# A change to a kernel

A Trainium2 kernel in raw Bass. Each change is traced through the code before it is run; then its result is given, and at the end why.

## The inputs

From the reference program:

~~~python
kernel_name = 'mk_adaln_d2_jaxref_r8_81fc1e'
~~~

The reference program's inputs, by name, type and shape:

~~~text
L0_attn_x: float32 [8, 512, 128]
L0_attn_w_qkv: float32 [3072, 128]
L0_attn_w_out: float32 [128, 1024]
L0_ffn_Wr: float32 [128, 8]
L0_ffn_W1: float32 [8, 128, 512]
L0_ffn_b1: float32 [8, 512]
L0_ffn_W2: float32 [8, 512, 128]
L0_ffn_b2: float32 [8, 128]
L0_c: float32 [8, 128]
L0_wmod: float32 [128, 768]
L1_attn_Wqkv: float32 [384, 128]
L1_attn_Wo: float32 [128, 128]
L1_ffn_w_gate: float32 [352, 128]
L1_ffn_w_up: float32 [352, 128]
L1_ffn_w_down: float32 [128, 352]
L1_c: float32 [8, 128]
L1_wmod: float32 [128, 768]
~~~

## The kernel

This version passes the check below. Parts that the changes do not touch are left out, as marked.

~~~python
from contextlib import ExitStack
import numpy as np
import concourse.bass as bass
from concourse import mybir
F32 = mybir.dt.float32
BF16 = mybir.dt.bfloat16
U32 = mybir.dt.uint32
I32 = mybir.dt.int32
ALU = mybir.AluOpType
ACT = mybir.ActivationFunctionType
AX = mybir.AxisListType
P = 128
C = 128
B, T = 8, 512
TILES = T // P
NT = B * TILES
H0, D = 16, 64
QUADS = H0 // 4
PAIRS = H0 // 2
WIN = 32
HALF = P // 2
KW = WIN + HALF
UNITS = QUADS * TILES
PIECES = 6
# ... lines 25 to 35 left out
MODS = 6
SA, CA, GA, SB, CB, GB = range(MODS)
# ... lines 38 to 42 left out
K_ID, K_COS, K_SIN, K_MASK, K_TRI = 0, 128, 640, 1152, 1152 + 2 * 2 * KW
# ... lines 44 to 48 left out
def wait(engine, sem, value):
    if not (isinstance(value, int) and value <= 0):
        engine.wait_ge(sem, value)
# ... lines 52 to 54 left out
    def turn(self, b, first=0):
# ... lines 56 to 60 left out
def constants():
    t = np.zeros((P, K_END), np.float32)
    t[:, K_ID:K_ID + P] = np.eye(P, dtype=np.float32)
    half = D // 2
# ... lines 65 to 71 left out
    for first in range(2):
        m = np.where(seen & ((k >= 0) | (np.arange(P)[:, None] >= HALF)) if first else seen, 0.0, NEG).astype(np.float32)
        t[:, K_MASK + first * 2 * KW:K_MASK + (first + 1) * 2 * KW] = np.tile(m, (1, 2))
# ... lines 75 to 82 left out
def phase_setup(nc, k):
    with ExitStack() as ctx:
# ... lines 85 to 91 left out
        ps = ctx.enter_context(nc.psum_tensor("ps_setup", [P, 4, 4, P], F32))
# ... lines 93 to 98 left out
        for g in range(2):
            groups.append(([wo_nat[:, 4 * g + i, :] for i in range(4)],
                           k.woT[:, 4 * g:4 * g + 4, :].rearrange("p a b -> p (a b)"), 1.0, ld_w1))
# ... lines 102 to 107 left out
        mod = Modulation(nc, k, ctx, 0, [ctx.enter_context(nc.psum_tensor(f"ps_mod{i}", [P, 512], F32)) for i in range(2)])
# ... lines 109 to 125 left out
        def _(pe):
# ... lines 127 to 129 left out
            for n, (sources, _, _, load) in enumerate(groups):
# ... lines 131 to 133 left out
                for i, s in enumerate(sources):
                    rows = s.shape[0]
                    last = nc.tensor.transpose(ps[:, n % 4, i, 0:rows], s, k.ident[0:rows, 0:rows])
# ... lines 137 to 140 left out
        def _(act):
            act.dma_start(k.wr[:, :], k.in_Wr).then_inc(ld_moe, 16)
            act.dma_start(k.b2[:, :, :], k.in_b2.unsqueeze(0).to_broadcast([P, E0, C])).then_inc(ld_moe, 16)
# ... lines 144 to 148 left out
        def _(dve):
# ... lines 150 to 152 left out
            nc.vector.tensor_copy(k.ident_bf[:, :], k.ident).then_inc(dve_stats, 1)
# ... lines 154 to 164 left out
            for n in range(1, len(groups), 2):
                dve.wait_ge(pe_group, n + 1)
                nc.vector.tensor_scalar(groups[n][1], source(n), groups[n][2], None, ALU.mult).then_inc(dve_copied, 1)
class Modulation:
# ... lines 169 to 182 left out
    def spread(self, sp):
# ... lines 184 to 187 left out
        wide = lambda j, bs: dram[bs, j * C:(j + 1) * C].unsqueeze(0).to_broadcast([P, bs.stop - bs.start, C])
        for j in (SA, CA):
            sp.dma_start(self.out[:, j, 0:1, :], wide(j, slice(0, 1))).then_inc(k.mod_first[self.layer], 16)
        for j in (SA, CA, GA, SB, CB, GB):
            bs = slice(1 if j in (SA, CA) else 0, B)
            sp.dma_start(self.out[:, j, bs, :], wide(j, bs)).then_inc(k.mod_rest[self.layer], 16)
    def turn(self, pe):
        pe.wait_ge(self.chain, 3)
        self.nc.tensor.transpose(self.banks[1][:, 0:B], self.si[:, :], self.k.ident[0:B, 0:B]).then_inc(self.multiplied, 1)
    def multiply(self, pe):
        nc, half = self.nc, 4 * C
# ... lines 199 to 201 left out
    def scalar(self, act):
        act.wait_ge(self.ld, 32)
        self.nc.scalar.activation(self.ex[:, :], self.c[:, :], ACT.Exp, scale=-1.0).then_inc(self.exped, 1)
    def link(self, dve, ins):
        ins.then_inc(self.chain, 1)
        self.n += 1
        dve.wait_ge(self.chain, self.n)
    def silu(self, dve):
        v, link = self.nc.vector, lambda ins: self.link(dve, ins)
        dve.wait_ge(self.exped, 1)
        link(v.tensor_scalar(self.ex[:, :], self.ex[:, :], 1.0, None, ALU.add))
        link(v.reciprocal(self.ex[:, :], self.ex[:, :]))
        link(v.tensor_tensor(self.si[:, :], self.ex[:, :], self.c[:, :], ALU.mult))
    def finish(self, dve):
        v, link = self.nc.vector, lambda ins: self.link(dve, ins)
# ... lines 217 to 219 left out
        col = lambda j: self.rows[:, j * C:(j + 1) * C]
        link(v.tensor_copy(self.rows[:, 0:4 * C], self.banks[0][0:B, :]))
        link(v.tensor_copy(self.rows[:, 4 * C:MODS * C], self.banks[1][0:B, 0:2 * C]))
        for j in (CA, CB):
            link(v.tensor_scalar(col(j), col(j), 1.0, None, ALU.add))
        for j in (GA, GB):
            link(v.tensor_scalar(self.sgn[:, :], col(j), 0.0, 2.0, ALU.is_ge, ALU.mult))
            link(v.tensor_scalar(self.sgn[:, :], self.sgn[:, :], -1.0, None, ALU.add))
            link(v.tensor_tensor(self.mag[:, :], self.sgn[:, :], col(j), ALU.mult))
            gate = v.scalar_tensor_tensor(out=col(j), in0=self.mag[:, :], scalar=0.25, in1=self.sgn[:, :], op0=ALU.max, op1=ALU.mult)
            if j == GA:
                link(gate)
        gate.then_inc(self.rows_ready, 1)
class Norm:
    def __init__(self, nc, k, ctx, name, by_sequence=False):
# ... lines 235 to 239 left out
    def finish(self, dve, own):
# ... lines 241 to 245 left out
        own.mark(v.tensor_scalar(mean, mean, 0.5, None, ALU.mult))
        own.mark(v.scalar_tensor_tensor(out=self.diff[:, :], in0=self.diff[:, :], scalar=0.25, in1=self.diff[:, :],
                                          op0=ALU.mult, op1=ALU.mult))
        dve.wait_ge(own.sem, own.mark(v.tensor_scalar(self.veps[:, :], self.veps[:, :], 1.0 / C, LN_EPS, ALU.mult, ALU.add)))
        v.tensor_tensor(self.veps[:, :], self.veps[:, :], self.diff[:, :], ALU.add).then_inc(self.var_ready, 1)
    def finish_one(self, dve, own, b):
# ... lines 252 to 258 left out
        own.mark(v.tensor_scalar(mean, mean, 0.5, None, ALU.mult))
        own.mark(v.scalar_tensor_tensor(out=diff, in0=diff, scalar=0.25, in1=diff, op0=ALU.mult, op1=ALU.mult))
        dve.wait_ge(own.sem, own.mark(v.tensor_scalar(veps, veps, 1.0 / C, LN_EPS, ALU.mult, ALU.add)))
# ... lines 262 to 274 left out
    def normalise(self, dve, own, b, out):
# ... lines 276 to 281 left out
        for t in range(TILES):
            last = self.nc.vector.tensor_scalar(out[:, t, :], k.x[:, b, t, :], mean[:, b, t:t + 1],
                                                rstd[:, b, t:t + 1], ALU.subtract, ALU.mult)
# ... lines 285 to 287 left out
    def modulate(self, dve, own, b, out, scale, shift):
        dve.wait_ge(own.sem, own.mark(self.normalise(dve, own, b, out)))
        wide = lambda j: self.k.mod[:, j, b, :].unsqueeze(1).to_broadcast([P, TILES, C])
        dve.wait_ge(own.sem, own.mark(self.nc.vector.tensor_tensor(out, out, wide(scale), ALU.mult)))
        return self.nc.vector.tensor_tensor(out, out, wide(shift), ALU.add)
# ... lines 293 to 296 left out
def phase_attention0(nc, k):
    with ExitStack() as ctx:
# ... lines 299 to 301 left out
        h, xn, xnT = sb("a0_h", [P, TILES, C]), sb("a0_xn", [P, TILES, C]), sb("a0_xnT", [C, T])
        junk, ms, mse, rms = sb("a0_squares", [P, TILES, C]), sb("a0_ms", [P, TILES]), sb("a0_mse", [P, TILES]), sb("a0_rms", [P, TILES])
        raw, swp, rcos = (sb(n, [P, 4, T]) for n in ("qk_raw", "qk_swapped", "qk_cos"))
        qk = sb("qk_roped", [P, 2, 2, 2, T])
        v, vw = sb("v_tok", [P, TILES, 4 * D]), sb("v_windows", [KW, 2, 2, TILES, 4 * D])
        prob = sb("prob", [P, 2, 4, KW])
        probT = sb("probT", [KW, 4, P])
        nmax, psum_, rsum = sb("neg_max", [P, 2, 4]), sb("prob_sum", [P, 2, 4]), sb("prob_rsum", [P, 2, 4])
        oT = sb("oT", [P, PAIRS, T])
# ... lines 311 to 318 stand in the diff
        exp_done, probT_ready, oT_ready = sem("exp_done"), sem("probT_ready"), sem("oT_ready")
        piece_out, square_done, xnT_ready = sem("piece_out"), sem("square_done"), sem("xnT_ready")
        max_ready, rsum_ready = sem("max_ready"), sem("rsum_ready")
        roped, h_ready, xn_ready, y_read = sem("roped"), sem("h_ready"), sem("xn_ready"), sem("y_read")
        mse_ready, rms_ready, cos_done, sin_done = sem("mse_ready"), sem("rms_ready"), sem("cos_done"), sem("sin_done")
        swapped = [sem(f"swapped{i}") for i in range(4)]
        own = Tally(sem("a0_dve_own"), 10)
        OWN_FIRST = 11
        block = ctx.enter_context(nc.Block())
# ... lines 328 to 337 left out
        def pieces_at(g, t, last):
            return [] if last and g + 2 >= QUADS else [(g + 2, m) for m in PLAN[t]]
# ... lines 340 to 342 left out
        def _(pe):
            def score(b, u):
                q, t = u // TILES, u % TILES
                s, par = u % 2, q % 2
                if t == 0:
                    wait(pe, roped, b * HALVES * QUADS + HALVES * q + HALVES)
                for j in range(2):
                    nc.tensor.matmul(psS[:, s, j, 0:2 * KW], k.ident_bf[:, :], k.mask[:, (t == 0) * 2 * KW:((t == 0) + 1) * 2 * KW],
                                     start=True, stop=False, skip_group_check=True)
                for i in range(2):
                    for a in range(2):
                        lo = 0 if t == 0 and a == 0 else WIN
                        q0 = t * P + a * HALF
                        for j in range(2):
                            rows = slice(D * j, D * j + D)
                            last = nc.tensor.matmul(psS[a * HALF:(a + 1) * HALF, s, j, i * KW + WIN - lo:(i + 1) * KW],
                                                    qk[rows, par, i, 0, q0:q0 + HALF],
                                                    qk[rows, par, i, 1, q0 - lo:q0 + HALF],
# ... lines 361 to 377 stand in the diff
                wait(pe, xn_ready, (b + 1) * TILES)
# ... lines 379 to 390 stand in the diff
                    last.then_inc(y_ready, 1)
            turn_x(0, None)
            wait(pe, v_zeroed, 1)
            wait(pe, xnT_ready, 1)
            for q in range(2):
                for m in range(PIECES):
                    project(0, q, m)
            score(0, 0)
            score(0, 1)
            def body(b, last):
                for u in range(UNITS):
                    g, t = divmod(u, TILES)
# ... lines 403 to 410 stand in the diff
                        score(b, u + 2)
                    pieces = pieces_at(g, t, last)
                    if u == 0:
# ... lines 414 to 435 stand in the diff
                wait(pe, piece_out, b * QUADS * PIECES + made)
                wait(pe, oT_ready, b * UNITS + 3 * TILES)
                out_project(b, list(range(PAIRS - 2)), True, False)
                wait(pe, oT_ready, b * UNITS + UNITS)
                out_project(b, [PAIRS - 2, PAIRS - 1], False, True)
# ... lines 441 to 454 stand in the diff
                if m not in VALUE:
# ... lines 456 to 467 stand in the diff
                if not (isinstance(b, int) and b == 0):
                    wait(act, square_done, b)
                for t in range(TILES):
                    last = nc.scalar.activation(junk[:, t, :], h[:, t, :], ACT.Square, accum_out=ms[:, t:t + 1])
# ... lines 472 to 502 stand in the diff
                        squares(b + 1)
                    if u == 7 and not last:
                        copy_xnT(b + 1)
                copy_oT(b, UNITS - 1)
            turns(act, body)
        @block.vector
        def _(dve):
            def maxes(b, u):
                wait(dve, scored, b * UNITS + u + 1)
                nc.vector.tensor_reduce(nmax[:, u % 2, :].rearrange("p (j i) -> p j i", j=2),
                                        psS[:, u % 2, :, 0:2 * KW].rearrange("p j (i w) -> p j i w", i=2),
                                        AX.X, ALU.max, negate=True).then_inc(max_ready, 1)
            def sines(b, q, half):
                wait(dve, swapped[half], (b * QUADS + q + 1) * 64)
                nc.vector.tensor_tensor(swp[:, half, :], swp[:, half, :], k.const[:, K_SIN:K_SIN + T], ALU.mult).then_inc(sin_done, 1)
            def rope(b, q, half):
                n = b * HALVES * QUADS + HALVES * q + half
                wait(dve, sin_done, n + 1)
                wait(dve, cos_done, n + 1)
                if not (isinstance(b, int) and b == 0 and q < 2):
                    wait(dve, scored, b * UNITS + (q - 1) * TILES)
                nc.vector.tensor_tensor(qk[:, q % 2, half // 2, half % 2, :], rcos[:, half, :], swp[:, half, :], ALU.add).then_inc(roped, 1)
            def normed(b):
                wait(dve, rms_ready, b + 1)
                if not (isinstance(b, int) and b == 0):
                    wait(dve, x_turned, b)
                for t in range(TILES):
                    nc.vector.tensor_scalar(xn[:, t, :], h[:, t, :], rms[:, t:t + 1], None, ALU.mult).then_inc(xn_ready, 1)
# ... lines 531 to 544 stand in the diff
            nc.vector.memset(vw[0:WIN, :, 0, 0, :], 0.0).then_inc(v_zeroed, 1)
            norm.finish(dve, own)
            dve.wait_ge(k.mod_first[0], 32)
            norm.modulate(dve, own, 0, h[:, :, :], CA, SA).then_inc(h_ready, 1)
            mean_squares(0)
            normed(0)
            for half in range(HALVES):
                sines(0, 0, half)
# ... lines 553 to 561 stand in the diff
            assert own.n == OWN_FIRST, own.n
            def body(b, last):
                own.turn(b, OWN_FIRST)
                for u in range(UNITS):
# ... lines 566 to 583 stand in the diff
                        if u == 2:
                            if isinstance(b, int) and b == 0:
                                dve.wait_ge(k.mod_rest[0], 16 * MODS)
                            dve.wait_ge(own.sem, scaled)
                            scaled = own.mark(nc.vector.tensor_tensor(h[:, :, :], h[:, :, :], wide(CA, b + 1), ALU.mult))
                        if u == 3:
                            dve.wait_ge(own.sem, scaled)
                            nc.vector.tensor_tensor(h[:, :, :], h[:, :, :], wide(SA, b + 1), ALU.add).then_inc(h_ready, 1)
                        if u == 5:
                            mean_squares(b + 1)
# ... lines 594 to 600 stand in the diff
                assert last or own.n == own.per, own.n
            turns(dve, body)
        @block.gpsimd
        def _(pool):
            def cosines(b, q, half):
                wait(pool, piece_out, b * QUADS * PIECES + q * PIECES + (1, 2, 4, 5)[half])
                nc.gpsimd.tensor_tensor(rcos[:, half, :], raw[:, half, :], k.const[:, K_COS:K_COS + T], ALU.mult).then_inc(cos_done, 1)
            def root(b):
                wait(pool, mse_ready, b + 1)
                nc.gpsimd.tensor_tensor(rms[:, :], mse[:, :], k.neghalf[:, 0:TILES], ALU.pow).then_inc(rms_ready, 1)
# ... lines 611 to 617 left out
            def body(b, last):
                for u in range(UNITS):
                    q, half = ahead(u, 7)
                    if not (last and q >= QUADS):
# ... lines 622 to 626 left out
        def _(sp):
            def swap(b, q, half):
                wait(sp, piece_out, b * QUADS * PIECES + q * PIECES + (1, 2, 4, 5)[half])
                for n in range(4):
                    m = n ^ 1
                    sp.dma_start(swp[32 * n:32 * n + 32, half, :], raw[32 * m:32 * m + 32, half, :]).then_inc(swapped[half], 16)
            def windows(q):
                par = q % 2
                sp.dma_start(vw[0:WIN, par, 0, 1:TILES, :], v[P - WIN:P, 0:TILES - 1, :]).then_inc(v_placed, 16)
                sp.dma_start(vw[WIN:KW, par, 0, :, :], v[0:HALF, :, :]).then_inc(v_placed, 16)
                sp.dma_start(vw[:, par, 1, :, :], v[P - KW:P, :, :]).then_inc(v_placed, 16)
            for half in range(HALVES):
                swap(0, 0, half)
            sp.wait_ge(piece_out, PIECES)
# ... lines 641 to 643 left out
            sp.wait_ge(piece_out, 2 * PIECES)
            def body(b, last):
                for u in range(UNITS):
                    g, t = divmod(u, TILES)
                    if t == 0 and not (last and g + 1 >= QUADS):
                        wait(sp, oT_ready, b * UNITS + g * TILES)
                        windows(g + 1)
                    q, half = ahead(u, 8)
                    if not (last and q >= QUADS):
                        swap(b, q, half)
            turns(sp, body)
def phase_router(nc, k):
    with ExitStack() as ctx:
# ... lines 657 to 669 left out
        psH = [ctx.enter_context(nc.psum_tensor(f"rt_psH{i}", [P, 512], F32)) for i in range(2)]
        psL = [ctx.enter_context(nc.psum_tensor(f"rt_psL{i}", [P, TILES, P], F32)) for i in range(2)]
        psC = ctx.enter_context(nc.psum_tensor("rt_psC", [P, 512], F32))
        psR = ctx.enter_context(nc.psum_tensor("rt_psR", [P, 512], F32))
# ... lines 674 to 677 left out
        shifted, exp_done, counted, totals, ranked, count_ready = (
            sem(f"rt_{n}") for n in ("shifted", "exp_done", "counted", "totals", "ranked", "count_ready"))
# ... lines 680 to 691 left out
        def _(pe):
            def body(b, s2):
                pe.wait_ge(h_ready, b + 1)
                wait(pe, hs_ready, b - 1)
                for t in range(TILES):
                    last = nc.tensor.transpose(psH[s2][:, t * P:(t + 1) * P], h[:, s2, t, :], k.ident)
# ... lines 698 to 710 left out
            for i in range(2):
                last = nc.tensor.transpose(psH[0][:, i * P:(i + 1) * P],
                                           s[:, i * NT // 2:(i + 1) * NT // 2, :].rearrange("p t e -> p (t e)"), k.ident)
# ... lines 714 to 719 left out
            nc.tensor.transpose(psH[1][:, 0:E0], wide_thr[:, :], k.ident[0:E0, 0:E0]).then_inc(pe_turned, 1)
# ... lines 721 to 728 left out
        def _(act):
            lt = ex[:, :, :].rearrange("p (b t) e -> p b (t e)", t=TILES)
            def body(b, s2):
                act.wait_ge(h_turned, b + 1)
                wait(act, logit, b - 1)
                nc.scalar.copy(hs[:, s2, :], psH[s2][:, :]).then_inc(hs_ready, 1)
                if not (isinstance(b, int) and b == 0):
                    take_logits(b - 1, 1 - s2)
            def take_logits(b, s2):
                act.wait_ge(logit, b + 1)
                nc.scalar.copy(lt[:, b, :], psL[s2][:, 0, 0:TILES * E0]).then_inc(logit_out, 1)
# ... lines 740 to 742 left out
            nc.scalar.activation(ex[:, :, :], s[:, :, :], ACT.Exp).then_inc(exp_done, 1)
# ... lines 744 to 764 left out
        def _(dve):
# ... lines 766 to 769 left out
            def link(ins):
                dve.wait_ge(own.sem, own.mark(ins))
# ... lines 772 to 780 left out
            wide = lambda a: a.unsqueeze(2).to_broadcast([P, NT, E0])
            dve.wait_ge(logit_out, B)
            link(nc.vector.tensor_reduce(top[:, :], ex[:, :, :], AX.X, ALU.max))
            nc.vector.tensor_tensor(s[:, :, :], ex[:, :, :], wide(top[:, :]), ALU.subtract).then_inc(shifted, 1)
            dve.wait_ge(exp_done, 1)
            link(nc.vector.tensor_reduce(den[:, :], ex[:, :, :], AX.X, ALU.add))
            link(nc.vector.reciprocal(den[:, :], den[:, :]))
            nc.vector.tensor_tensor(s[:, :, :], ex[:, :, :], wide(den[:, :]), ALU.mult).then_inc(scores_ready, 1)
# ... lines 789 to 794 left out
            per_expert = lambda a: a.unsqueeze(1).to_broadcast([P, NT, E0])
            def look(turn, i):
                n = turn * LOOK + i
                with nc.allow_low_precision("counts up to 256 are exact"):
                    nc.vector.tensor_scalar(hitT[:, :], sT[:, :], cand[:, :].bitcast(F32), 0.0, ALU.is_ge, ALU.add,
                                            accum_out=reached[:, :]).then_inc(counted, 1)
                dve.wait_ge(totals, n + 1)
                at = lambda table, n: table[:, bass.ds(n, 1)]
                dve.wait_ge(search.sem, search.mark(nc.vector.tensor_scalar(
                    drop[:, :], psC[:, 0:1], float(CAP), at(k.const, n + K_BITS), ALU.is_lt, ALU.mult)))
# ... lines 805 to 812 left out
            nc.vector.tensor_copy(wide_thr[:, :], cand[0:E0, :].bitcast(F32).to_broadcast([E0, P])).then_inc(thr_ready, 1)
# ... lines 814 to 833 left out
        self.xn, self.binade, self.total = (t[:, 0:n] for t in bufs[0:3])
# ... lines 835 to 869 left out
    last = []
# ... lines 871 to 878 left out
    return [sb(t, n) for t in ("xn", "binade", "total")] + [sb(t, n // BLK) for t in ("amax", "scale", "inv")]
# ... lines 880 to 900 left out
        last, = fp4(self.nc, dve, self.own, [Fp4(self.w[:, :], self.q[:, :], self.WIDTH, self.bufs)])
# ... lines 902 to 924 left out
def phase_experts(nc, k):
    with ExitStack() as ctx:
# ... lines 927 to 947 left out
        psY = ctx.enter_context(nc.psum_tensor("ex_psY", [P, SLOTS, C], F32))
# ... lines 949 to 1020 left out
        def _(act):
# ... lines 1022 to 1026 left out
            def copy_hT(e, par):
                act.wait_ge(x_turned, e + 1)
                nc.scalar.copy(hT[:, par, 0, :], psX[:, 0, :]).then_inc(hT_act, 1)
            def body(e, par, turn, first, last_pair):
                for i in range(2):
                    for d in range(KD):
# ... lines 1033 to 1037 left out
                        nc.scalar.activation(hid[:, d, i, :], psH[n % 2][:, :], ACT.Gelu,
                                             bias=b1[:, par, d:d + 1]).then_inc(gelu_done, 1)
# ... lines 1040 to 1102 left out
        def _(dve):
            def link(ins):
                dve.wait_ge(own.sem, own.mark(ins))
# ... lines 1106 to 1123 left out
            for g in range(GROUPS):
                one_hot(low, 1, g, slice(0, NT)).then_inc(lows, 1)
                dve.wait_ge(lows, g + 1)
                nc.vector.tensor_tensor(low_of[:, 1, :, :, :].rearrange("p t e l -> p t (e l)"),
                                        low[:, :, :, :].rearrange("p t e l -> p t (e l)"),
                                        iota[:, :].unsqueeze(2).to_broadcast([P, NT, P]), ALU.mult).then_inc(weighed, 1)
# ... lines 1130 to 1147 left out
            def body(e, par, turn, first, last_pair):
# ... lines 1149 to 1152 left out
                for i in range(2):
                    slots = slice(4 * i, 4 * i + 4)
                    dve.wait_ge(down_done, 2 * e + 1 + i)
                    nc.vector.tensor_tensor(y[:, par, slots, :], psY[:, slots, :],
                                            k.b2[:, bass.ds(e, 1), :].to_broadcast([P, 4, C]), ALU.add).then_inc(psY_read, 1)
                    dve.wait_ge(psY_read, 2 * e + 1 + i)
                    dve.wait_ge(kept, e + 1)
                    nc.vector.tensor_tensor(y[:, par, slots, :], y[:, par, slots, :],
                                            gate[:, par, slots].unsqueeze(2).to_broadcast([P, 4, C]), ALU.mult).then_inc(y_ready, 1)
# ... lines 1162 to 1168 left out
def phase_attention1(nc, k):
    with ExitStack() as ctx:
# ... lines 1171 to 1179 left out
        prob, probT = sb("a1_prob", [P, 2, T]), sb("a1_probT", [P, 2, TILES, P])
        nmax, psum_, rsum = sb("a1_nmax", [P, 2, 1]), sb("a1_sum", [P, 2, 1]), sb("a1_rsum", [P, 2, 1])
        o, oT, ymul = sb("a1_o", [P, 2, C]), sb("a1_oT", [C, 2, T]), sb("a1_ymul", [P, TILES, C])
        ps = lambda name: ctx.enter_context(nc.psum_tensor(f"a1_{name}", [P, 512], F32))
        psS, psT = [ps("psS0"), ps("psS1")], [ps("psT0"), ps("psT1")]
        psO, psOT, psQ, psY = ps("psO"), ps("psOT"), ps("psQ"), ps("psY")
        scored, turned, applied, o_turned, projected, x_turned, y_ready = (
            sem(n) for n in ("scored", "turned", "applied", "o_turned", "projected", "x_turned", "y_ready"))
        exp_done, probT_ready, oT_ready, piece_out, hT_ready = (sem(n) for n in ("exp", "probT", "oT", "piece_out", "hT"))
        max_ready, rsum_ready, o_ready, h_ready, y_read = (sem(n) for n in ("max", "rsum", "o", "h", "y_read"))
# ... lines 1190 to 1201 left out
        def _(pe):
            def turn_x(b):
                pe.wait_ge(h_ready, b + 1)
                wait(pe, piece_out, 3 * b)
# ... lines 1206 to 1208 left out
            def project(b, m):
                pe.wait_ge(hT_ready, b + 1)
                wait(pe, piece_out, 3 * b + m)
                if m < 2:
                    last = nc.tensor.matmul(psQ[:, :], k.w1qkvT[:, m * C:(m + 1) * C], hT[:, :], start=True, stop=True)
                else:
                    for t in range(TILES):
                        last = nc.tensor.matmul(psQ[:, t * C:(t + 1) * C], hT[:, t * P:(t + 1) * P], k.w1qkvT[:, 2 * C:3 * C],
                                                start=(t == 0), stop=True, skip_group_check=True)
                last.then_inc(projected, 1)
            def score(b, par, u):
                par = (par + u // U1) % 2
                t, j = divmod(u % U1, H1)
                if u % U1 == 0:
                    pe.wait_ge(piece_out, 3 * (b + u // U1) + 2)
# ... lines 1224 to 1226 left out
            def turn_o(b, par, t):
                pe.wait_ge(o_ready, b * U1 + 2 * t + 2)
                wait(pe, oT_ready, b * TILES + t)
                nc.tensor.transpose(psOT[:, 0:P], o[:, t % 2, :], k.ident).then_inc(o_turned, 1)
            def out_project(b, par):
                pe.wait_ge(oT_ready, (b + 1) * TILES)
                wait(pe, y_read, b)
# ... lines 1234 to 1243 left out
            def body(b, par, first, next1, next2):
                for u in range(U1):
                    t, j = divmod(u, H1)
                    n = b * U1 + u
                    pe.wait_ge(exp_done, n + 1)
# ... lines 1249 to 1260 left out
                    if u == 0:
                        pe.wait_ge(piece_out, 3 * b + 3)
# ... lines 1263 to 1278 left out
        def _(act):
            def exps(b, u):
                n = b * U1 + u
                act.wait_ge(max_ready, n + 1)
                wait(act, rsum_ready, n - 1)
                nc.scalar.activation(prob[:, u % 2, :], psS[u % 2][:, :], ACT.Exp, bias=nmax[:, u % 2, :],
                                     accum_out=psum_[:, u % 2, :]).then_inc(exp_done, 1)
            def copy_hT(b):
                act.wait_ge(x_turned, b + 1)
                nc.scalar.copy(hT[:, :], psQ[:, :]).then_inc(hT_ready, 1)
            def piece(b, par, m):
                act.wait_ge(projected, 3 * b + m + 1)
                out = (qT[:, par, :], kT[:, par, :], v[:, par, :, :].rearrange("p t c -> p (t c)"))[m]
                nc.scalar.copy(out, psQ[:, :]).then_inc(piece_out, 1)
            def copy_oT(b, par, t):
                act.wait_ge(o_turned, b * TILES + t + 1)
                nc.scalar.copy(oT[:, par, t * P:(t + 1) * P], psOT[:, 0:P]).then_inc(oT_ready, 1)
# ... lines 1296 to 1300 left out
            def body(b, par, first, next1, next2):
                for u in range(U1):
# ... lines 1303 to 1305 left out
                    nc.scalar.copy(probT[:, u % 2, :, :].rearrange("p c q -> p (c q)"), psT[u % 2][:, :]).then_inc(probT_ready, 1)
# ... lines 1307 to 1333 left out
        def _(dve):
# ... lines 1335 to 1337 left out
            def add_experts(b):
                gb = k.mod0[:, GB, b, :].unsqueeze(1).to_broadcast([P, TILES, C])
                dve.wait_ge(own.sem, own.mark(nc.vector.tensor_tensor(mul[:, :, :], k.total[:, b, :, :], gb, ALU.mult)))
# ... lines 1341 to 1345 left out
            def maxes(b, u):
                dve.wait_ge(scored, b * U1 + u + 1)
                nc.vector.tensor_reduce(nmax[:, u % 2, :], psS[u % 2][:, :], AX.X, ALU.max, negate=True).then_inc(max_ready, 1)
            def residual(b):
                dve.wait_ge(y_ready, b + 1)
                ga = k.mod[:, GA, b, :].unsqueeze(1).to_broadcast([P, TILES, C])
                nc.vector.tensor_tensor(ymul[:, :, :], psY[:, :].rearrange("p (t c) -> p t c", t=TILES), ga, ALU.mult).then_inc(y_read, 1)
                dve.wait_ge(y_read, b + 1)
                dve.wait_ge(own.sem, own.mark(nc.vector.tensor_tensor(k.x[:, b, :, :], k.x[:, b, :, :], ymul[:, :, :], ALU.add)))
# ... lines 1355 to 1366 left out
            def body(b, par, first, next1, next2):
                for u in range(U1):
                    t, j = divmod(u, H1)
                    n = b * U1 + u
                    dve.wait_ge(exp_done, n + 1)
                    wait(dve, o_ready, n - 1 if u else n)
                    nc.vector.reciprocal(rsum[:, u % 2, :], psum_[:, u % 2, :]).then_inc(rsum_ready, 1)
# ... lines 1374 to 1376 left out
                    dve.wait_ge(rsum_ready, n + 1)
                    nc.vector.tensor_scalar(o[:, t % 2, j * D:(j + 1) * D], psO[:, j * D:(j + 1) * D], rsum[:, u % 2, :], None,
                                            ALU.mult).then_inc(o_ready, 1)
# ... lines 1380 to 1405 left out
def phase_ffn1(nc, k):
    with ExitStack() as ctx:
# ... lines 1408 to 1413 left out
        ymul = sb("f1_ymul", [P, TILES, C])
        h_bufs, x_bufs = fp4_buffers(nc, ctx, "f1h", TILES * F1), fp4_buffers(nc, ctx, "f1x", TILES * C)
        ps = lambda name: ctx.enter_context(nc.psum_tensor(f"f1_{name}", [P, 512], F32))
        psG, psU, psHT = ([ps(f"{n}{i}") for i in range(2)] for n in ("psG", "psU", "psHT"))
        psX, psY = ps("psX"), ps("psY")
        xq_ready, x_turned, xqT_ready, gated, gate_out, hq_ready, h_turned, hqT_ready, y_ready, y_read, y_sum = (
            sem(n) for n in ("xq", "x_turned", "xqT", "gated", "gate_out", "hq", "h_turned", "hqT", "y", "y_read", "y_sum"))
# ... lines 1421 to 1440 left out
        def _(pe):
# ... lines 1442 to 1455 left out
            def down_project(b):
# ... lines 1457 to 1462 left out
                wait(pe, y_read, b)
# ... lines 1464 to 1480 left out
        def _(act):
            def copy_xqT(b):
                act.wait_ge(x_turned, b + 1)
                wait(act, gated, b * TILES)
                nc.scalar.copy(xqT[:, :], psX[:, :]).then_inc(xqT_ready, 1)
            def copies(b, par):
                wait(act, hq_ready, b - 1)
                for t in range(TILES):
                    act.wait_ge(gated, b * TILES + t + 1)
                    nc.scalar.activation(silu[:, par, t, :], psG[t % 2][:, 0:F1], ACT.Silu)
                    nc.scalar.copy(up[:, par, t, :], psU[t % 2][:, 0:F1]).then_inc(gate_out, 1)
# ... lines 1492 to 1508 left out
        def _(pool):
            def modulate(b):
                wide = lambda j: k.mod[:, j, b, :].unsqueeze(1).to_broadcast([P, TILES, C])
                pool.wait_ge(normed, b + 1)
                nc.gpsimd.tensor_tensor(h[:, :, :], h[:, :, :], wide(CB), ALU.mult).then_inc(modulated, 1)
                pool.wait_ge(modulated, 2 * b + 1)
                nc.gpsimd.tensor_tensor(h[:, :, :], h[:, :, :], wide(SB), ALU.add).then_inc(modulated, 1)
            def product(b, par):
                pool.wait_ge(gate_out, (b + 1) * TILES)
                flat = lambda t: t[:, par, :, :].rearrange("p t f -> p (t f)")
                nc.gpsimd.tensor_tensor(flat(silu), flat(silu), flat(up), ALU.mult).then_inc(gated_up, 1)
            def add(b):
                pool.wait_ge(y_read, b + 1)
                nc.gpsimd.tensor_tensor(k.x[:, b, :, :], k.x[:, b, :, :], ymul[:, :, :], ALU.add).then_inc(y_sum, 1)
# ... lines 1523 to 1550 left out
        def _(dve):
# ... lines 1552 to 1557 left out
            def residual(b):
# ... lines 1559 to 1561 left out
                nc.vector.tensor_tensor(ymul[:, :, :], psY[:, :].rearrange("p (t c) -> p t c", t=TILES), gb, ALU.mult).then_inc(y_read, 1)
# ... lines 1563 to 1599 left out
def build(nc, t, out):
# ... lines 1601 to 1604 left out
    with ExitStack() as ctx:
# ... lines 1606 to 1613 left out
        k.ident = k.const[:, K_ID:K_ID + P]
# ... lines 1615 to 1618 left out
        k.wqkvT = weights0[:, 0:3 * H0 * D]
        k.woT = weights0[:, 3 * H0 * D:4 * H0 * D].rearrange("p (a c) -> p a c", c=C)
# ... lines 1621 to 1628 left out
        if STOP >= 2:
            with ExitStack() as moe:
                k.chosen = moe.enter_context(nc.sbuf_tensor("chosen", [P, NT, E0], BF16))
                dram = lambda name, shape, dt: nc.dram_tensor(name, shape, dt, kind="Internal").ap()
# ... lines 1633 to 1655 left out
~~~

## The check

Each version is built for the chip and then run in the instruction-level simulator with its race detector on. The run must end, and the outputs must be finite and agree with the reference within bounds. A version can fail by a data race, a semaphore race, a deadlock, NaN or inf, wrong values, a read of memory that it has not written, or a refusal by the build. The simulator fills memory that was never written with NaN and refuses most reads of bytes that still belong to an earlier tile.

## Change 1, to the kernel above

~~~diff
--- before.py
+++ after.py
@@ -311,8 +311,8 @@
         ymul = sb("y_mul", [P, TILES, C])
         psS = ctx.enter_context(nc.psum_tensor("psS", [P, 2, 2, 512], F32))
         psT = ctx.enter_context(nc.psum_tensor("psT", [P, 4, P], F32))
-        psO = ctx.enter_context(nc.psum_tensor("psO", [P, 2, 512], F32))
-        psQ = ctx.enter_context(nc.psum_tensor("psQ", [P, 512], F32))
+        psO = ctx.enter_context(nc.psum_tensor("psO", [P, 2 * P], F32))
+        psQ = ctx.enter_context(nc.psum_tensor("psQ", [P, 2, 512], F32))
         scored, turned, applied = sem("scored"), sem("turned"), sem("applied")
         normed_ready, v_placed, v_zeroed = sem("normed_ready"), sem("v_placed"), sem("v_zeroed")
         projected, x_turned, y_ready = sem("projected"), sem("x_turned"), sem("y_ready")
@@ -361,17 +361,17 @@
                                                     start=False, stop=True, skip_group_check=True)
                 last.then_inc(scored, 1)
             def project(b, q, m):
-                wait(pe, piece_out, b * QUADS * PIECES + q * PIECES + m)
+                wait(pe, piece_out, b * QUADS * PIECES + q * PIECES + m - 1)
                 g = q % QUADS
                 if m not in VALUE:
                     half = half_of(m)
                     col = (half % 2) * H0 * D + (2 * g + half // 2) * P
-                    last = nc.tensor.matmul(psQ[:, :], k.wqkvT[:, col:col + P], xnT[:, :], start=True, stop=True)
+                    last = nc.tensor.matmul(psQ[:, m % 2, :], k.wqkvT[:, col:col + P], xnT[:, :], start=True, stop=True)
                 else:
                     col = 2 * H0 * D + g * 4 * D
                     for i in range(2):
                         t = 2 * VALUE.index(m) + i
-                        last = nc.tensor.matmul(psQ[:, i * 4 * D:(i + 1) * 4 * D], xnT[:, t * P:(t + 1) * P],
+                        last = nc.tensor.matmul(psQ[:, m % 2, i * 4 * D:(i + 1) * 4 * D], xnT[:, t * P:(t + 1) * P],
                                                 k.wqkvT[:, col:col + 4 * D], start=(i == 0), stop=True, skip_group_check=True)
                 last.then_inc(projected, 1)
             def turn_x(b, pieces):
@@ -379,12 +379,12 @@
                 if pieces is not None:
                     wait(pe, piece_out, pieces)
                 for t in range(TILES):
-                    last = nc.tensor.transpose(psQ[:, t * P:(t + 1) * P], xn[:, t, :], k.ident)
+                    last = nc.tensor.transpose(psQ[:, 0, t * P:(t + 1) * P], xn[:, t, :], k.ident)
                 last.then_inc(x_turned, 1)
             def out_project(b, pairs, first, last_):
                 for t in range(TILES):
                     for p in pairs:
-                        last = nc.tensor.matmul(psQ[:, t * C:(t + 1) * C], oT[:, p, t * P:(t + 1) * P], k.woT[:, p, :],
+                        last = nc.tensor.matmul(psQ[:, 0, t * C:(t + 1) * C], oT[:, p, t * P:(t + 1) * P], k.woT[:, p, :],
                                                 start=(first and t == 0 and p == pairs[0]),
                                                 stop=(p == PAIRS - 1), skip_group_check=True)
                 if last_:
@@ -403,8 +403,8 @@
                     par = g % 2
                     wait(pe, probT_ready, b * UNITS + u)
                     for i in range(4):
-                        if i % 2 == 0:
-                            wait(pe, normed_ready, b * 2 * UNITS + 2 * u + i // 2 + 1)
+                        if i == 0:
+                            wait(pe, normed_ready, b * UNITS + u + 1)
                         ins = nc.tensor.transpose(psT[0:KW, i, :], prob[:, u % 2, i, :], k.ident)
                     ins.then_inc(turned, 1)
                     if not (last and u + 2 >= UNITS):
@@ -414,22 +414,20 @@
                         wait(pe, y_read, b)
                     if u == 8 and not last:
                         wait(pe, xnT_ready, b + 2)
-                    for q, m in pieces[:1]:
+                    for q, m in pieces:
                         project(b, q, m)
                     wait(pe, probT_ready, b * UNITS + u + 1)
-                    wait(pe, oT_ready, b * UNITS + u - 1)
+                    wait(pe, oT_ready, b * UNITS + u)
                     if t == 0:
                         wait(pe, v_placed, (b * QUADS + g + 1) * 48)
                     for i in range(2):
                         for a in range(2):
                             for j in range(2):
                                 hd = slice((2 * i + j) * D, (2 * i + j + 1) * D)
-                                ins = nc.tensor.matmul(psO[D * j:D * j + D, u % 2, i * P + a * HALF:i * P + (a + 1) * HALF],
+                                ins = nc.tensor.matmul(psO[D * j:D * j + D, i * P + a * HALF:i * P + (a + 1) * HALF],
                                                        vw[:, par, a, t, hd], probT[:, 2 * j + i, a * HALF:(a + 1) * HALF],
                                                        start=True, stop=True, skip_group_check=True)
                     ins.then_inc(applied, 1)
-                    for q, m in pieces[1:]:
-                        project(b, q, m)
                     if u == 7 and not last:
                         turn_x(b + 1, (b + 1) * QUADS * PIECES)
                 made = QUADS * PIECES if last else (QUADS + 2) * PIECES
@@ -441,14 +439,14 @@
             turns(pe, body)
         @block.scalar
         def _(act):
-            def exps(b, u, j):
+            def exps(b, u):
                 s = u % 2
-                if j == 0:
-                    wait(act, max_ready, b * UNITS + u + 1)
-                for i in range(2):
-                    last = nc.scalar.activation(prob[:, s, 2 * j + i, :], psS[:, s, j, i * KW:(i + 1) * KW], ACT.Exp,
-                                                bias=nmax[:, s, 2 * j + i:2 * j + i + 1],
-                                                accum_out=psum_[:, s, 2 * j + i:2 * j + i + 1])
+                wait(act, max_ready, b * UNITS + u + 1)
+                for j in range(2):
+                    for i in range(2):
+                        last = nc.scalar.activation(prob[:, s, 2 * j + i, :], psS[:, s, j, i * KW:(i + 1) * KW], ACT.Exp,
+                                                    bias=nmax[:, s, 2 * j + i:2 * j + i + 1],
+                                                    accum_out=psum_[:, s, 2 * j + i:2 * j + i + 1])
                 last.then_inc(exp_done, 1)
             def piece(b, q, m):
                 wait(act, projected, b * QUADS * PIECES + q * PIECES + m + 1)
@@ -456,12 +454,12 @@
                     half = half_of(m)
                     if not (isinstance(b, int) and b == 0 and q == 0):
                         wait(act, roped, b * HALVES * QUADS + HALVES * (q - 1) + half + 1)
-                    ins = nc.scalar.copy(raw[:, half, :], psQ[:, :])
+                    ins = nc.scalar.copy(raw[:, half, :], psQ[:, m % 2, :])
                 else:
                     first = 2 * VALUE.index(m)
                     if first == 0:
                         wait(act, v_placed, (b * QUADS + q) * 48)
-                    ins = nc.scalar.copy(v[:, first:first + 2, :], psQ[:, :].rearrange("p (t d) -> p t d", t=2))
+                    ins = nc.scalar.copy(v[:, first:first + 2, :], psQ[:, m % 2, :].rearrange("p (t d) -> p t d", t=2))
                 ins.then_inc(piece_out, 1)
             def squares(b):
                 wait(act, h_ready, b + 1)
@@ -472,31 +470,28 @@
                 last.then_inc(square_done, 1)
             def copy_xnT(b):
                 wait(act, x_turned, b + 1)
-                nc.scalar.copy(xnT[:, :], psQ[:, :]).then_inc(xnT_ready, 1)
+                nc.scalar.copy(xnT[:, :], psQ[:, 0, :]).then_inc(xnT_ready, 1)
             def copy_oT(b, u):
                 g, t = divmod(u, TILES)
                 wait(act, applied, b * UNITS + u + 1)
                 nc.scalar.copy(oT[:, 2 * g:2 * g + 2, t * P:(t + 1) * P],
-                               psO[:, u % 2, 0:2 * P].rearrange("p (i q) -> p i q", i=2)).then_inc(oT_ready, 1)
+                               psO[:, :].rearrange("p (i q) -> p i q", i=2)).then_inc(oT_ready, 1)
             squares(0)
             copy_xnT(0)
             for q in range(2):
                 for m in range(PIECES):
                     piece(0, q, m)
-            exps(0, 0, 0)
-            exps(0, 0, 1)
+            exps(0, 0)
+            exps(0, 1)
             def body(b, last):
                 for u in range(UNITS):
                     g, t = divmod(u, TILES)
-                    more = not (last and u + 1 >= UNITS)
-                    if more:
-                        exps(b, u + 1, 0)
                     wait(act, turned, b * UNITS + u + 1)
                     nc.scalar.copy(probT[:, :, :], psT[0:KW, :, :]).then_inc(probT_ready, 1)
-                    if more:
-                        exps(b, u + 1, 1)
                     if u > 0:
                         copy_oT(b, u - 1)
+                    if not (last and u + 2 >= UNITS):
+                        exps(b, u + 2)
                     for q, m in pieces_at(g, t, last):
                         piece(b, q, m)
                     if u == 4 and not last:
@@ -531,14 +526,13 @@
             def mean_squares(b):
                 wait(dve, square_done, b + 1)
                 nc.vector.tensor_scalar(mse[:, :], ms[:, :], 1.0 / C, RMS_EPS, ALU.mult, ALU.add).then_inc(mse_ready, 1)
-            def inverse(b, u, j):
-                wait(dve, exp_done, b * 2 * UNITS + 2 * u + j + 1)
-                nc.vector.reciprocal(rsum[:, u % 2, 2 * j:2 * j + 2], psum_[:, u % 2, 2 * j:2 * j + 2]).then_inc(rsum_ready, 1)
-            def divide(b, u, j):
-                wait(dve, rsum_ready, b * 2 * UNITS + 2 * u + j + 1)
-                heads = prob[:, u % 2, 2 * j:2 * j + 2, :]
-                nc.vector.tensor_tensor(heads, heads, rsum[:, u % 2, 2 * j:2 * j + 2].unsqueeze(2).to_broadcast([P, 2, KW]),
-                                        ALU.mult).then_inc(normed_ready, 1)
+            def divide(b, u):
+                n = b * UNITS + u + 1
+                wait(dve, exp_done, n)
+                nc.vector.reciprocal(rsum[:, u % 2, :], psum_[:, u % 2, :]).then_inc(rsum_ready, 1)
+                wait(dve, rsum_ready, n)
+                nc.vector.tensor_tensor(prob[:, u % 2, :, :], prob[:, u % 2, :, :],
+                                        rsum[:, u % 2, :].unsqueeze(2).to_broadcast([P, 4, KW]), ALU.mult).then_inc(normed_ready, 1)
             def wide(j, b):
                 return k.mod[:, j, b, :].unsqueeze(1).to_broadcast([P, TILES, C])
             own.turn(0)
@@ -553,9 +547,7 @@
                 rope(0, 0, half)
             maxes(0, 0)
             maxes(0, 1)
-            for j in range(2):
-                inverse(0, 0, j)
-                divide(0, 0, j)
+            divide(0, 0)
             for half in range(2):
                 sines(0, 1, half)
                 rope(0, 1, half)
@@ -566,18 +558,14 @@
                     more = not (last and u + 1 >= UNITS)
                     q, half = ahead(u, 6)
                     roping = not (last and q >= QUADS)
+                    if more:
+                        divide(b, u + 1)
                     if roping:
                         sines(b, q, half)
-                    if more:
-                        inverse(b, u + 1, 0)
-                        divide(b, u + 1, 0)
+                    if not (last and u + 2 >= UNITS):
+                        maxes(b, u + 2)
                     if roping:
                         rope(b, q, half)
-                    if not (last and u + 2 >= UNITS):
-                        maxes(b, u + 2)
-                    if more:
-                        inverse(b, u + 1, 1)
-                        divide(b, u + 1, 1)
                     if not last:
                         if u == 1:
                             scaled = own.mark(norm.normalise(dve, own, b + 1, h[:, :, :]))
@@ -594,7 +582,7 @@
                         if u == 6:
                             normed(b + 1)
                 wait(dve, y_ready, b + 1)
-                nc.vector.tensor_tensor(ymul[:, :, :], psQ[:, :].rearrange("p (t c) -> p t c", t=TILES), wide(GA, b), ALU.mult).then_inc(y_read, 1)
+                nc.vector.tensor_tensor(ymul[:, :, :], psQ[:, 0, :].rearrange("p (t c) -> p t c", t=TILES), wide(GA, b), ALU.mult).then_inc(y_read, 1)
                 wait(dve, y_read, b + 1)
                 dve.wait_ge(own.sem, own.mark(nc.vector.tensor_tensor(k.x[:, b, :, :], k.x[:, b, :, :], ymul[:, :, :], ALU.add)))
                 measure(nc, k, own, b)
~~~

### Trace

1. The hunks in order.
 - PSUM: `psO` shrinks from `[P, 2, 512]` to `[P, 2 * P]`, and `psQ` grows from `[P, 512]` to `[P, 2, 512]`.
 - `project`: uses slot `m % 2` of `psQ` and waits one piece less on `piece_out`.
 - `turn_x`, `out_project`: use slot 0.
 - PE body: one `normed_ready` wait per unit, all pieces before the applied matmuls, and `oT_ready` up from `u - 1` to `u`.
 - ACT: `exps(b, u)` does all four heads with one `exp_done`; the body runs `exps(b, u + 2)`; the prologue does units 0 and 1. `piece`, `copy_xnT`, `copy_oT` are re-indexed.
 - DVE: `inverse` and the halved `divide` merge into `divide(b, u)`. The body order is divide(u+1), sines, maxes(u+2), rope. The residual reads `psQ[:, 0, :]`.

2. PSUM space. psS is 2·2·2 KiB = 8 KiB, psT 2 KiB, psO 1 KiB, psQ 4 KiB, so 15 KiB in all, or 16 KiB with psO taking a whole bank. Both fit the 16 KiB. Does psQ start on a bank boundary after a 1 KiB psO? The Trainium skill says one matmul output stays in one bank, so a psQ at byte 11264 would make `psQ[:, 0, :]` straddle two. With psO rounded to a bank, psQ starts at 12288 and each slot is one bank. The printed lines do not show how the allocator places a 1 KiB tensor; this remains a residual risk, not a finding.

3. psQ slots in `project`. `PIECES` is 6, so with n = 6q+m, `m % 2` equals n % 2 across quads and sequences. The wait is `piece_out >= n - 1`, so pieces 0..n-2 have been copied and the last user of the slot, n-2, is out.
 - First trips: n=0 waits on -1 and n=1 on 0, both skipped by `wait` for constants. Slot 0 held the turned x, but `wait(pe, xnT_ready, 1)` precedes and means `copy_xnT` has read it.
 - Middle: n=12 waits on 11, so piece 10 (m=4, slot 0) is out.
 - ACT copies slot 1 while PE writes slot 0 in another bank, so those two need no order.

4. Slot 0's other users. `turn_x(b + 1, (b + 1) * QUADS * PIECES)` runs at u=7 (g=1, t=3). The pieces projected by then reach quad 3 of sequence b, in total (b+1)·24, and the wait asks for exactly that. The next project is at u=8, behind `wait(pe, xnT_ready, b + 2)`. Before `out_project` PE waits for `made`, b·24+36 normally, every piece so far. The next body has `wait(pe, y_read, b)` at u=0 ahead of `project`, so the residual read is complete. No project falls between the two halves of the accumulation, so the first half's written bits survive.

5. Does the single psO slot get overwritten early? The matmuls of unit u wait `oT_ready >= b*UNITS + u`, meaning units up to u-1 are copied. At u=0 of b=1 the value is 16, met by `copy_oT(b, UNITS - 1)` at the end of ACT's body. Each matmul has `start=True` and accumulates nothing, so clearing bits in its own quadrants does no harm.

6. Semaphore counts after merging. `exp_done`, `rsum_ready` and `normed_ready` each rise once per unit. Consumers ask `n = b*UNITS+u+1` in `divide` and `b * UNITS + u + 1` in PE. Prologue: `exps(0, 0)`, `exps(0, 1)`, `divide(0, 0)`. The bodies then do exps u+2 and divide u+1, which covers 2.. and 1.. without a gap; the guards stop both at unit 15 in the last body. `exp_done` sits on the fourth activation, and the Trainium skill makes the ScalarE queue strict FIFO.

7. Double-buffered attention tiles, slot u%2.
 - psS: `score(u+2)` follows PE's `normed_ready >= u+1`, which follows `exp_done` for u, which follows `max_ready` for u. Both readers are done.
 - prob: `exps(u+2)` follows `wait(act, turned, ... u + 1)`, so the transposes of u have finished reading.
 - psum_: that same turned value follows `normed_ready` u, behind the reciprocal.
 - nmax: `maxes(u+2)` waits for scored u+3, itself after exp u.
 - rsum: the reciprocal of u+2 waits for exp u+2, after turned u, after the multiply that read rsum.
 - psT: `wait(pe, probT_ready, b * UNITS + u)` still precedes the transposes; probT is rewritten only after `turned` u, whose PE stream follows the earlier applied matmuls.
 The same-engine reciprocal-to-multiply read keeps its wait, `wait(dve, rsum_ready, n)`.

8. Can the new order close a cycle? Take iteration u.
 - PE needs `normed_ready` u+1, from DVE iteration u-1. It turns, scores u+2, projects.
 - DVE divides u+1, needing exps(u+1) from ACT iteration u-1, then sines, then maxes(u+2), needing PE's score.
 - ACT copies probT, copies oT u-1 (applied at PE iteration u-1), and runs exps(u+2) after DVE's maxes. PE then meets `probT_ready` and `oT_ready`.
 For u=0: normed 1 is from the prologue, scored reaches 3, max_ready 3, exp_done 3. No arrow returns.

9. Rope inside that chain. Taking `ahead(u, 6)` as the (u+6)th half in fours, consistent with the prologue: u=2 gives quad 2 half 0. Its score wait is 4, less than the 5 already waited for by maxes(4). `score(4)` on PE at u=2 needs roped 8: 4+2 from the prologue plus u=0 and u=1 make 8. At u=14, `score(16)` needs 20 of this sequence's count, reached after DVE u=13. PLAN is left out. A second piece in one iteration still needs a piece two earlier, and ACT's pieces follow only work PE issues before projecting, so no cycle appears even there.

10. v windows. `windows(g + 1)` waits `oT_ready` at b·16+4g. `copy_oT(4g-1)` runs in ACT iteration 4g, after the pieces of iteration 4g-1, so v for quad g+1 is complete in ACT order. The value pieces of quad g+2 wait `v_placed` before overwriting v.

11. Operands. `prob[:, u % 2, :, :]` and the broadcast rsum are both [P, 4, 96] with rsum index 2j+i, as psum_ is written. `psO[:, :].rearrange("p (i q) -> p i q", i=2)` gives two 128-wide halves, matching `i * P + a * HALF`. ACT and DVE may read PSUM.

12. Weighing: counts, slots and queue order all agree. The riskiest new access is `project` writing the other psQ bank while ACT still copies, closed by `piece_out ... + m - 1` with even PIECES. Only bank placement of psQ behind the short psO is undecided. A pass is forecast.

Verdict before the run: it passes the check (chance of passing: 83 in 100).

### Result

The version passed the check.

## Why change 1 passed

A near version failed with a data race:

~~~text
PsumBankConflict: PSUM bank conflict (core 0): PE WRITE(psO) and the earlier Activation READ(psO) both use PSUM bank 5, partitions 0-31, and nothing orders them: the earlier instruction is Activation instruction #42 and engine PE is only synchronized with Activation instructions through #41.
Prior Instruction I-2030 : ACT TensorCopy wait:S[applied]>=1 out=[dt.float32@oT_set:[[4096, 128], [512, 2], [1, 128]]] in=[dt.float32@psO_set:[[512, 128], [1, 256]]]  update:S[oT_ready]++1
[cut]
~~~

From that version to this one:

~~~diff
--- before.py
+++ after.py
@@ -312,5 +312,5 @@
         psS = ctx.enter_context(nc.psum_tensor("psS", [P, 2, 2, 512], F32))
         psT = ctx.enter_context(nc.psum_tensor("psT", [P, 4, P], F32))
-        psO = ctx.enter_context(nc.psum_tensor("psO", [P, 2, 2 * P], F32))
+        psO = ctx.enter_context(nc.psum_tensor("psO", [P, 2 * P], F32))
         psQ = ctx.enter_context(nc.psum_tensor("psQ", [P, 2, 512], F32))
         scored, turned, applied = sem("scored"), sem("turned"), sem("applied")
@@ -410,16 +410,4 @@
                     if not (last and u + 2 >= UNITS):
                         score(b, u + 2)
-                    wait(pe, probT_ready, b * UNITS + u + 1)
-                    wait(pe, oT_ready, b * UNITS + u - 1)
-                    if t == 0:
-                        wait(pe, v_placed, (b * QUADS + g + 1) * 48)
-                    for i in range(2):
-                        for a in range(2):
-                            for j in range(2):
-                                hd = slice((2 * i + j) * D, (2 * i + j + 1) * D)
-                                ins = nc.tensor.matmul(psO[D * j:D * j + D, u % 2, i * P + a * HALF:i * P + (a + 1) * HALF],
-                                                       vw[:, par, a, t, hd], probT[:, 2 * j + i, a * HALF:(a + 1) * HALF],
-                                                       start=True, stop=True, skip_group_check=True)
-                    ins.then_inc(applied, 1)
                     pieces = pieces_at(g, t, last)
                     if u == 0:
@@ -429,4 +417,16 @@
                     for q, m in pieces:
                         project(b, q, m)
+                    wait(pe, probT_ready, b * UNITS + u + 1)
+                    wait(pe, oT_ready, b * UNITS + u)
+                    if t == 0:
+                        wait(pe, v_placed, (b * QUADS + g + 1) * 48)
+                    for i in range(2):
+                        for a in range(2):
+                            for j in range(2):
+                                hd = slice((2 * i + j) * D, (2 * i + j + 1) * D)
+                                ins = nc.tensor.matmul(psO[D * j:D * j + D, i * P + a * HALF:i * P + (a + 1) * HALF],
+                                                       vw[:, par, a, t, hd], probT[:, 2 * j + i, a * HALF:(a + 1) * HALF],
+                                                       start=True, stop=True, skip_group_check=True)
+                    ins.then_inc(applied, 1)
                     if u == 7 and not last:
                         turn_x(b + 1, (b + 1) * QUADS * PIECES)
@@ -476,5 +476,5 @@
                 wait(act, applied, b * UNITS + u + 1)
                 nc.scalar.copy(oT[:, 2 * g:2 * g + 2, t * P:(t + 1) * P],
-                               psO[:, u % 2, :].rearrange("p (i q) -> p i q", i=2)).then_inc(oT_ready, 1)
+                               psO[:, :].rearrange("p (i q) -> p i q", i=2)).then_inc(oT_ready, 1)
             squares(0)
             copy_xnT(0)
~~~

The change most easily breaks at `psO`. It goes from two slots of one bank each (`[P, 2, 512]`) to a single slot of 1 KiB, which PE rewrites every unit while ACT copies it out. `wait(pe, oT_ready, b * UNITS + u)`, ahead of the matmuls, orders unit u's writes after the copy of unit u-1.

The near version packed both slots into one bank (`[P, 2, 2 * P]` is 2 KiB) and kept `wait(pe, oT_ready, b * UNITS + u - 1)`. ACT instruction I-2030 waits `applied>=1`, so it is the copy of unit 0. PE's write for unit 1 asked only for `oT_ready` 0, which holds before that copy has run; the copy raises it to 1. The message names bank 5 and says PE is synchronized only through ACT #41, while the read is #42. The two halves hold different bytes, but the rule, in the message and in the Trainium skill's PSUM page, goes by bank and 32-partition quadrant.

The passing kernel before the change also had `u - 1`. There `u % 2` chose a separate bank, so the write and the copy never met.

For `psQ`, each slot is 2 KiB, `project` waits for all pieces through n-2, and `PIECES` is even, so the slots alternate across quads.

On a chip. No chip run of this version is shown, and a pass in the simulator leaves that open.

The trace in hindsight. The forecast was right. Step 5 decided it: it read `oT_ready >= b*UNITS + u` as meaning units up to u-1 are copied, which also rules out the near version's bank conflict. Step 12 named the `psQ` slots as the riskiest access, while the near run broke at `psO`; step 5 had already closed that.

Steps 4 and 9 rested on left-out lines (`PLAN`, `ahead`), and step 2 on an unseen allocator. The pass settles step 2's doubt: no `psQ` slot placement was refused. The near message places `psO` in bank 5, as psS's four banks and psT's one would give.

To carry over. When a PSUM double buffer is packed into one bank or reduced to one slot, recount the wait before the rewrite: a wait two units back is enough on its own only while the slots of successive units share no bank and 32-partition quadrant.
